# A change to a kernel

A Trainium2 kernel in raw Bass. Each change is traced through the code before it is run; then its result is given, and at the end why.

## The inputs

From the reference program:

~~~python
kernel_name = 'mk_conv_seq_d1_conv_nchw256_r2_a9ddb2'
~~~

The reference program's inputs, by name, type and shape:

~~~text
x: float32 [2, 128, 56, 56]
L0_conv_pos_w: float32 [128, 1, 3, 3]
L0_conv_pos_b: float32 [128]
L0_conv_n1_w: float32 [128]
L0_conv_n1_b: float32 [128]
L0_conv_n2_w: float32 [128]
L0_conv_n2_b: float32 [128]
L0_conv_wq_w: float32 [3, 128, 128]
L0_conv_wq_b: float32 [3, 128]
L0_conv_wk_w: float32 [3, 128, 128]
L0_conv_wk_b: float32 [3, 128]
L0_conv_wv_w: float32 [3, 128, 128]
L0_conv_wv_b: float32 [3, 128]
L0_conv_pj_w: float32 [3, 128, 128]
L0_conv_pj_b: float32 [3, 128]
L0_conv_s1_w: float32 [64, 128]
L0_conv_s1_b: float32 [64]
L0_conv_s2_w: float32 [1, 64]
L0_conv_s2_b: float32 [1]
L0_conv_g_w: float32 [3, 128]
L0_conv_g_b: float32 [3]
L0_conv_pin_w: float32 [512, 128]
L0_conv_dw_w: float32 [3, 3, 1, 512]
L0_conv_pout_w: float32 [128, 256]
~~~

## The kernel

This version passes the check below. Parts that the changes do not touch are left out, as marked.

~~~python
from contextlib import ExitStack
import numpy as np
import concourse.bass as bass
from concourse import mybir
F32 = mybir.dt.float32
BF16 = mybir.dt.bfloat16
U32 = mybir.dt.uint32
ALU = mybir.AluOpType
ACT = mybir.ActivationFunctionType
AX = mybir.AxisListType
ds = bass.ds
C = 128
IMAGES = 2
SIDE = 56
PIX = SIDE * SIDE
HEADS, DH = 8, 16
BLOCK = 8
# ... lines 18 to 24 left out
BANDS = SIDE // BLOCK
BAND = BLOCK * SIDE
SUBC = 7
SUB = BLOCK * SUBC
SUBS = SIDE // SUBC
TILE = 2 * SUB
TILES = SUBS // 2
KROWS = BLOCK + WIN - 1
KCOLS = SUBC + WIN - 1
HCOLS = (7, KCOLS - 7)
HKEYS = [n * KROWS for n in HCOLS]
KEYS = max(HKEYS)
KBAND = KROWS * PSIDE
TCOLS = 2 * SUBC + WIN - 1
PAIRS = HEADS // 2
VH = DH + 1
VROW = HEADS * VH
QUAD = 32
KC = 2 * NBLK + 2 * TOPK
SC = PAIRS * KC
TERMS = ((0, 0), (0, 1), (1, 0), (1, 1), (0, 2), (2, 0))
# ... lines 46 to 51 stand in the diff
WNAMES = ("wq0", "wq1", "wq2", "wk0", "wk1", "wk2", "wv0", "wv1", "wv2", "pj0", "pj1")
WCOL = {n: C * k for k, n in enumerate(WNAMES)}
WCOL["s1"] = C * len(WNAMES)
WCOL["pin"] = WCOL["s1"] + C // 2
WCOL["pout"] = WCOL["pin"] + 2 * HID
WCOL["pj2"] = WCOL["pout"] + HID
NW = WCOL["pj2"] + 2 * C
V_POSW, V_POSB, V_N1W, V_N1B, V_N2W, V_N2B, V_BQ, V_BK, V_DW, V_S1B, V_S2, V_GW = 0, 9, 10, 11, 12, 13, 14, 17, 20, 56, 57, 58
NV = 61
R_BV, R_GB, R_S2B, NR = 0, 3 * C, 3 * C + 3, 3 * C + 4
CI, CH, CVM, CIO, CM, CD, CG, CE = 0, 128, 136, 204, 205, 208, 336, 464
NC32 = CE + SC
TAPS = [(dy, dx) for dy in (-1, 0, 1) for dx in (-1, 0, 1)]
SIDE_TAPS = [t for t in range(9) if t != 4]
def shape_constants():
# ... lines 67 to 70 left out
        for rows, o in ((slice(e * NBLK, (e + 1) * NBLK), 0), (slice(2 * NBLK + e * TOPK, 2 * NBLK + (e + 1) * TOPK), 1)):
# ... lines 72 to 83 left out
    cq = np.zeros((32, SUBS, BLOCK, SUBC), np.float32)
    X, x = np.arange(PSIDE).reshape(-1, 1), np.arange(SIDE).reshape(SUBS, 1, SUBC)
# ... lines 86 to 88 left out
        cq[j] = np.where((j >= r) & (j < r + WIN), 0, -BIG)
        ck[14 + j] = X % 14 == j
        cq[14 + j] = np.where((j - x) % 14 < WIN, 0, -BIG)
    ck[28] = X % 28 < 6
    ck[29] = (X % 28 >= 14) & (X % 28 < 20)
    tile, rel = x // 14, x % 14
    cq[28] = np.where(tile % 2 == 0, np.where(rel >= 6, -BIG, 0), np.where(rel <= 7, -BIG, 0))
    cq[29] = np.where(tile % 2 == 1, np.where(rel >= 6, -BIG, 0), np.where(rel <= 7, -BIG, 0))
    ck[30:] = 1
# ... lines 98 to 104 stand in the diff
            return stack.enter_context(nc.sbuf_tensor(name, shape, dt))
        sems = {}
        def sem(name):
            if name not in sems:
                sems[name] = ctx.enter_context(nc.semaphore(name))
            return sems[name]
        q_dram = nc.dram_tensor("q_parts", [3, C, IMAGES, PIX], BF16, kind="Internal").ap()
        k_dram = nc.dram_tensor("k_parts", [3, C, IMAGES, BANDS * KBAND], BF16, kind="Internal").ap()
        v_dram = nc.dram_tensor("v_rows", [IMAGES, PSIDE, PSIDE, VROW], F32, kind="Internal").ap()
        v_flat = v_dram.rearrange("i r c v -> i (r c) v")
        PS = ctx.enter_context(nc.psum_tensor("banks", [128, 8, 512], F32))
# ... lines 116 to 122 left out
        meanw = sb("meanw", [128, 128])
        epsc = sb("epsc", [128, 1])
        X = sb("X", [128, IMAGES, PIX])
        G = sb("G", [TILE, IMAGES, BANDS, 12, 4])
        c1 = sb("c1", [128, 8])
# ... lines 128 to 175 left out
        with ExitStack() as s2:
# ... lines 177 to 179 left out
            MV = [sb(f"MV{n}", [35, TILE], BF16, s2) for n in range(2)]
            PC = [sb(f"PC{n}", [KC, PAIRS * TILE], F32, s2) for n in range(2)]
# ... lines 182 to 186 left out
        with ExitStack() as s3:
            K = [sb(f"K{m}", [128, HEADS * KBAND + 64], BF16, s3) for m in range(IMAGES)]
            Q = [sb(f"Q{m}", [128, HEADS, BAND], BF16, s3) for m in range(IMAGES)]
# ... lines 190 to 194 left out
            OB = [sb(f"OB{n}", [128, 2, BAND], F32, s3) for n in range(2)]
            RD = sb("RD", [128, 2, BAND], F32, s3)
            ON = [sb(f"ON{n}", [128, 2, BAND], F32, s3) for n in range(2)]
            yt = sb("yt", [128, BAND], F32, s3)
            stage = sb("stage", [128, KBAND + BAND], F32, s3)
# ... lines 200 to 211 stand in the diff
            return vec[0:p, col:col + n]
        LOADS = 6
# ... lines 214 to 227 left out
        def at(i, k, lag, per, total):
# ... lines 229 to 233 left out
            return per * i + (k - lag), i + turn, place
        def run_loop(eng, body, turns, tail):
            body(0, False)
            with eng.Fori(1, turns) as i:
                body(i, False)
            if tail:
# ... lines 240 to 246 stand in the diff
            jobs = [("A", k + LEAD)]
            if k % 4 == 3:
                jobs.append(("S", (k + 5) // 4))
            if k % 16 == 3:
                jobs.append(("D", (k - 19) // 16))
            if k % 16 == 9:
# ... lines 253 to 259 stand in the diff
        PAPER = sum(len(pa_jobs(k)) for k in range(WB))
        assert PAPER % 2 == 0
# ... lines 262 to 264 left out
        for q in range(-PRE, WB * (BANDS + 1)):
# ... lines 266 to 289 left out
        def window_places(i, kind):
            if kind == "head":
                return range(-PRE, 0)
            return range(0, NTAIL + 16) if kind == "tail" else range(0, WB)
        def run_window(eng, body):
            body(0, range(-PRE, WB))
            with eng.Fori(1, BANDS - 1) as i:
# ... lines 297 to 303 stand in the diff
            return per * i + n, t, r
        def kband(i, img):
            return (i, img)
        @block.sync
        def _(sp):
            sp.dma_start(X[:, 0, :], x[0]).then_inc(sem("x0_loaded"), 16)
            sp.dma_start(vec[:], vecs).then_inc(sem("loaded"), 16)
            sp.dma_start(W[:], wts).then_inc(sem("loaded"), 16)
            sp.dma_start(X[:, 1, :], x[1]).then_inc(sem("x1_loaded"), 16)
            sp.dma_start(row[:], rows).then_inc(sem("loaded"), 16)
            sp.dma_start(pjrow[:], pjb).then_inc(sem("loaded"), 16)
            sp.dma_start(cst[:], c32).then_inc(sem("loaded"), 16)
            for n, (m, which, at0, cols) in enumerate(pjobs):
                sp.wait_ge(sem("parts_ready"), n + 1)
                dst = (k_dram if which == "k" else q_dram)[:, :, m, at0:at0 + cols]
                sp.dma_start(dst.rearrange("t c n -> c t n"), pk[n % 2][:, :, 0:cols]).then_inc(sem(f"parts_stored{n % 2}"), 16)
            for n, (m, g, k) in enumerate(vjobs):
                sp.wait_ge(sem("v_ready"), n + 1)
                dst = v_flat[m, 496 * g:496 * g + 124 * k, :].rearrange("(t p) v -> p t v", p=124)
                sp.dma_start(dst, vst[n % 2][:, 0:k, :]).then_inc(sem(f"v_stored{n % 2}"), 16)
            sp.wait_ge(sem("c_added"), CT)
            for n in range(2):
                sp.wait_ge(sem(f"parts_stored{n}"), 16 * (NPJ // 2))
                sp.wait_ge(sem(f"v_stored{n}"), 16 * (NVJ // 2))
            sp.dma_start(stage[96:128, :], cmask).then_inc(sem("stage_loaded"), 16)
            def load_band(i, img):
# ... lines 330 to 332 left out
                for t, (a, b) in enumerate(TERMS):
                    sp.dma_start(kd[DH * t:DH * (t + 1), :, :], k_dram[b, :, img, kb].rearrange("(h d) n -> d h n", h=HEADS)).then_inc(done, 16)
                    sp.dma_start(Q[img][DH * t:DH * (t + 1), :, :], q_dram[a, :, img, qb].rearrange("(h d) n -> d h n", h=HEADS)).then_inc(done, 16)
            def body(i, ks):
# ... lines 337 to 343 stand in the diff
                            if k - 1 in smax:
                                before = smax[k - 1]
                            else:
                                before = jobs_before_turn(i) - 1
                            sp.wait_ge(sem("w_slot_read"), before + 1)
# ... lines 349 to 359 stand in the diff
                                c0 = SUBC * c + HCOLS[0] * h
                                src = v_dram[img, ds(t * BLOCK, KROWS), c0:c0 + HCOLS[h], :].rearrange("r c v -> c r v")
                                sp.dma_start(Vw[r % 4][0:HKEYS[h], h, :], src).then_inc(sem(f"w_values{r % 4}"), 16)
                    if k % 16 == 0:
                        nj = wjob(i, k // 16 + 1, 2, 2 * BANDS)
                        if nj is not None:
                            prev = wjob(i, k - 1)
                            if prev is not None:
                                sp.wait_ge(sem("w_scores"), prev[0] + 1)
                            load_band(nj[1], nj[2])
# ... lines 370 to 375 stand in the diff
                sp.dma_start(out[m, :, b * BAND:(b + 1) * BAND], zo[n % 2][:]).then_inc(sem(f"z_stored{n % 2}"), 16)
            for n in range(2):
                sp.wait_ge(sem(f"z_stored{n}"), 16 * (IMAGES * BANDS // 2))
        @block.gpsimd
        def _(pool):
            g = nc.gpsimd
            g.memset(ones[:], 1.0).then_inc(sem("consts"), 1)
            g.memset(meanw[:], 1.0 / C).then_inc(sem("consts"), 1)
            g.memset(epsc[:], EPS).then_inc(sem("consts"), 1)
# ... lines 385 to 408 left out
            g.memset(c1[:, 3:4], 0.0).then_inc(sem("w_zeroed"), 1)
            def w_body(i, ks):
                for k, kind, n, slot, before, last_use in pa_list(i, ks):
                    if kind == "D":
                        num, t, r = wjob(i, n, 2, 2 * BANDS)
                        pool.wait_ge(sem("w_slot_read"), before + 1)
                        if not (isinstance(num, int) and num < 2):
# ... lines 416 to 421 stand in the diff
            tr = nc.tensor.transpose
            ident = cst[:, CI:CI + 128]
            def bank(b, p=128, n=512, at0=0):
                return PS[0:p, b, at0:at0 + n]
# ... lines 426 to 429 left out
            mm(bank(0, 64, 98), w("s1", 64), blk2, start=True, stop=True).then_inc(sem("p_hid"), 1)
            for m in range(IMAGES):
                last = tr(bank(1, NBLK, C, C * m), blk[:, m, :], ident)
# ... lines 433 to 439 left out
            for m in range(IMAGES):
                last = mm(bank(2, C, TOPK, 8 * m), blkT[:, m, :], onehot[:, m, 0:TOPK], start=True, stop=True)
            last.then_inc(sem("p_ksel"), 1)
            pe.wait_ge(sem("rows_ready"), 2)
            for m in range(IMAGES):
# ... lines 445 to 448 left out
                for n, name in enumerate(("wv0", "wv1")):
                    mm(bank(1, KC, C, C * n), R[:, m, :], w(name), start=True, stop=False)
                    last = mm(bank(1, KC, C, C * n), ones[0:1, 0:KC], row[0:1, C * n:C * (n + 1)], start=False, stop=True)
# ... lines 452 to 506 left out
            def c_body(i, tail):
                for k in range(CLAG if tail else CB):
# ... lines 509 to 540 left out
                    if a:
# ... lines 542 to 546 left out
                        for j in range(PAIRS):
                            last = mm(bank(5, TILE, 68, 68 * j), PC[r % 2][:, TILE * j:TILE * (j + 1)], VB[img][:, j, :], start=True, stop=True)
# ... lines 549 to 575 left out
            def w_body(i, ks):
                lst = pa_list(i, ks)
                for k in ks:
# ... lines 579 to 582 left out
                    for _, kind, n, slot, before, last_use in mine:
                        if kind == "A":
# ... lines 585 to 590 left out
                            for e in range(2):
                                h = 2 * hp + e
                                last = mm(pslot(slot, TILE)[:, e, 0:KROWS * TCOLS], Q[img][0:SHIFT0, h, c * TILE:(c + 1) * TILE],
# ... lines 594 to 600 stand in the diff
                            tr(dst, wnb[r % 2][:].rearrange("p a h -> p (a h)"), identb[:]).then_inc(sem("w_slot"), 1)
                    jb = wjob(i, k)
                    if jb:
                        num, t, r = jb
                        img, q = divmod(r, STEPJ)
                        c, h2 = divmod(q, 2)
                        if q % 4 == 0:
                            tl = (num // 4) if isinstance(num, int) else (t * (WB // 4) + r // 4)
                            par = (r // 4) % 2
                            pe.wait_ge(sem(f"w_shift{par}"), (t * (WB // 8) + (r // 8) + 1) * 16)
                        if not (isinstance(num, int) and num < 2):
                            pe.wait_ge(sem("w_exp"), num - 1)
                        for h in range(HEADS):
                            first = h * KBAND + (SUBC * c + HCOLS[0] * h2) * KROWS
                            last = mm(PS[:, 4 + r % 2, h * SUB:(h + 1) * SUB], K[img][:, first:first + 128],
# ... lines 616 to 618 left out
                    if jb:
# ... lines 620 to 626 left out
                        for h in range(HEADS):
                            u, b = divmod(h, 4)
                            last = mm(PS[QUAD * b:QUAD * b + VH, 6 + s % 2, u * SUB:(u + 1) * SUB], Vw[s % 4][0:HKEYS[r % 2], r % 2, VH * h:VH * (h + 1)],
# ... lines 630 to 632 left out
                    for _, kind, n, slot, before, last_use in mine:
                        if kind == "D":
# ... lines 635 to 637 left out
                            for u in range(2):
                                last = mm(PS[:, 2 * slot + u, 0:BAND], cst[:, CD:CD + C], OB[r][:, u, :], start=True, stop=True)
                            last.then_inc(sem("w_slot"), 1)
                        if kind == "Y":
                            num, t, r = wjob(i, n, 2, 2 * BANDS)
                            pe.wait_ge(sem("w_norm"), num + 1)
                            slot_free(last_use)
                            for u in range(2):
# ... lines 646 to 684 stand in the diff
            act.wait_ge(sem("loaded"), 16 * 5)
            act.wait_ge(sem("p_hid"), 1)
            a(hs[:], PS[0:64, 0, 0:98], ACT.Gelu, bias=v(V_S1B, 1, 64)).then_inc(sem("hid"), 1)
            a(identb[:], cst[0:TILE, CI:CI + TILE], ACT.Copy).then_inc(sem("identb"), 1)
            for m in range(IMAGES):
                act.wait_ge(sem("conv_done"), m + 1)
                for b in range(BANDS):
                    src = FP[:, m, PAD + BLOCK * b:PAD + BLOCK * (b + 1), PAD:PAD + SIDE].rearrange("p r (s c) -> p s r c", c=SUBC)
                    dst = XT[:, m, b * BAND:(b + 1) * BAND].rearrange("p (s r c) -> p s r c", s=SUBS, c=SUBC)
                    a(dst, src, ACT.Copy).then_inc(sem("tile_order"), 1)
# ... lines 695 to 697 left out
            for n, (m, which, at0, cols) in enumerate(pjobs):
# ... lines 699 to 704 left out
                    act.wait_ge(sem("c1"), 3)
                bias = v(V_BK + 2) if which == "k" else c1[:, 2:3]
# ... lines 707 to 740 left out
            for m in range(IMAGES):
                kd = K[m][MASK0:128, 0:HEADS * KBAND].rearrange("p (h n) -> p h n", h=HEADS)
                a(kd, bc(stage[MASK0:128, 0:KBAND].unsqueeze(1), [32, HEADS, KBAND]), ACT.Copy).then_inc(sem("stacks"), 1)
                a(Q[m][MASK0:128, :, :], bc(stage[MASK0:128, KBAND:KBAND + BAND].unsqueeze(1), [32, HEADS, BAND]), ACT.Copy).then_inc(sem("stacks"), 1)
            def w_body(i, ks):
                for k in ks:
                    jb = wjob(i, k)
                    if jb:
                        num, t, r = jb
                        act.wait_ge(sem("w_scores"), num + 1)
                        if not (isinstance(num, int) and num < 4):
                            act.wait_ge(sem("w_products"), num - 3)
# ... lines 753 to 759 stand in the diff
                            act.wait_ge(sem("w_products"), 2 * num + 2)
                            if c == 0 and not (isinstance(num, int) and num < WB // 2):
                                act.wait_ge(sem("w_norm"), 2 * t + img - 1)
                            src = PS[:, 6 + r % 2, 0:2 * SUB].rearrange("p (u n) -> p u n", u=2)
                            a(OB[img][:, :, c * SUB:(c + 1) * SUB], src, ACT.Copy).then_inc(sem("w_out"), 1)
# ... lines 765 to 799 stand in the diff
            chain = [0]
            def link(ins):
                chain[0] += 1
                ins.then_inc(sem("v_chain"), 1)
                dve.wait_ge(sem("v_chain"), chain[0])
            dve.wait_ge(sem("loaded"), 16 * 5)
            ve.tensor_scalar(c1[:, 0:1], v(V_POSW + 4), 1.0, None, ALU.add).then_inc(sem("c1"), 1)
# ... lines 807 to 825 stand in the diff
                src = bs1[:, m, :, :].rearrange("p (y r) b -> p y b r", r=BLOCK)
                link(ve.tensor_reduce(blk[:, m, :].rearrange("p (y b) -> p y b", b=NBS), src, AX.X, ALU.add))
            ve.tensor_scalar(blk[:], blk[:], 1.0 / BLOCK ** 2, None, ALU.mult).then_inc(sem("blk_ready"), 1)
# ... lines 829 to 839 left out
            ve.tensor_scalar(gl[:, 0, 0:3], v(V_GW, 3), v(V_N1W), None, ALU.mult).then_inc(sem("c1"), 1)
            ve.memset(gl[:, 1, 3:4], 1.0 / C).then_inc(sem("c1"), 1)
# ... lines 842 to 851 left out
            for m in range(IMAGES):
# ... lines 853 to 856 left out
                for e in range(2):
                    for kk, o, n in ((k0, NBLK * e, NBLK), (k1, 2 * NBLK + TOPK * e, TOPK)):
                        last = ve.tensor_tensor(KM[:, :, o:o + n], bc(kk[:].unsqueeze(1), [128, PAIRS, n]), bc(hm[:, :, e:e + 1], [128, PAIRS, n]), ALU.mult)
# ... lines 860 to 933 left out
            def c_body(i, tail):
                for k in range(CLAG if tail else CB):
# ... lines 936 to 960 left out
                    if s:
# ... lines 962 to 977 left out
                        for ty in range(2):
                            o = oc[r % 2][:, C * ty:C * (ty + 1)].rearrange("p (j e d) -> p j e d", e=2, d=DH)
                            last = ve.tensor_tensor(o, pv[:, :, 32 * ty:32 * (ty + 1)].rearrange("p j (e d) -> p j e d", e=2),
# ... lines 981 to 983 left out
                    if s:
# ... lines 985 to 987 left out
                        xs = XT[:, img, ds(t * BAND + c * TILE, TILE)]
# ... lines 989 to 994 left out
            def w_body(i, ks):
                lst = pa_list(i, ks)
                for k in ks:
                    mine = [e for e in lst if e[0] == k]
                    def paj(kinds):
                        for _, kind, n, slot, before, last_use in mine:
# ... lines 1001 to 1003 left out
                            if kind == "A":
                                num, t, r = wjob(i, n)
                                tl, hp = divmod(r, 4)
                                if hp == 0 and not (isinstance(num, int) and num < 8):
                                    dve.wait_ge(sem("w_split"), t * (WB // 4) + tl - 1)
                                src = PS[0:TILE, 2 * slot:2 * slot + 2, 0:KROWS * TCOLS]
                                ve.tensor_reduce(wn[tl % 2][:, 2 * hp:2 * hp + 2], src, AX.X, ALU.max, negate=True).then_inc(sem("w_slot_read"), 1)
                                if hp == 3:
                                    dve.wait_ge(sem("w_slot_read"), before + 1)
                                    if not (isinstance(num, int) and num < 8):
                                        dve.wait_ge(sem("w_slot"), before - 5)
                                    ve.tensor_copy(wnb[tl % 2][:, 0, :], wn[tl % 2][:]).then_inc(sem("w_high"), 1)
# ... lines 1016 to 1022 stand in the diff
                                ve.tensor_copy(nT[r % 2][:], src).then_inc(sem("w_slot_read"), 1)
                            if kind == "D":
                                num, t, r = wjob(i, n, 2, 2 * BANDS)
# ... lines 1026 to 1028 left out
                            if kind == "Y":
                                num, t, r = wjob(i, n, 2, 2 * BANDS)
                                if not (isinstance(num, int) and num < 1):
                                    dve.wait_ge(sem("w_y"), num)
                                ve.tensor_tensor(yt[:], PS[:, 2 * slot, 0:BAND], GB[:, r, ds(t * BAND, BAND)], ALU.mult).then_inc(sem("w_slot_read"), 1)
                                o = X[:, r, ds(t * BAND, BAND)].rearrange("p (r s c) -> p s r c", s=SUBS, c=SUBC)
                                xs = XT[:, r, ds(t * BAND, BAND)].rearrange("p (s r c) -> p s r c", s=SUBS, c=SUBC)
                                dve.wait_ge(sem("w_slot_read"), before + 1)
# ... lines 1037 to 1080 stand in the diff
    from concourse.bass_utils import run_bass_kernel_spmd as _run
    a = {n.replace("L0_conv_", ""): np.ascontiguousarray(t) for n, t in inputs.items()}
    pj2 = np.zeros((4, QUAD, 2, C), np.float32)
    pj2[:, 0:DH] = a["pj_w"][2].T.reshape(2, 4, DH, C).transpose(1, 2, 0, 3)
    wts = np.concatenate(
        [a["wq_w"][0], a["wq_w"][1], a["wq_w"][2].T, a["wk_w"][0].T, a["wk_w"][1].T, a["wk_w"][2].T,
         a["wv_w"][0].T, a["wv_w"][1].T, a["wv_w"][2].T, a["pj_w"][0].T, a["pj_w"][1].T,
         a["s1_w"].T, a["pin_w"].T, a["pout_w"].T[0:C], a["pout_w"].T[C:], pj2.reshape(C, 2 * C)], 1)
    vecs = np.zeros((128, NV), np.float32)
# ... lines 1090 to 1092 left out
    vecs[:, V_BQ:V_BQ + 3] = a["wq_b"].T
    vecs[:, V_BK:V_BK + 3] = a["wk_b"].T
    for g in range(4):
        vecs[:, V_DW + 9 * g:V_DW + 9 * (g + 1)] = a["dw_w"].reshape(9, 2 * HID)[:, C * g:C * (g + 1)].T
    vecs[0:64, V_S1B] = a["s1_b"]
# ... lines 1098 to 1105 stand in the diff
    build(nc, out=out, **args)
    r = _run(nc, [{f"in_{n}": np.ascontiguousarray(t) for n, t in arrays.items()}], core_ids=[0])
    return r.results[0]["out_y"].reshape(_OUT)
~~~

## The check

Each version is built for the chip and then run in the instruction-level simulator with its race detector on. The run must end, and the outputs must be finite and agree with the reference within bounds. A version can fail by a data race, a semaphore race, a deadlock, NaN or inf, wrong values, a read of memory that it has not written, or a refusal by the build. The simulator fills memory that was never written with NaN and refuses most reads of bytes that still belong to an earlier tile.

## Change 1, to the kernel above

~~~diff
--- before.py
+++ after.py
@@ -46,6 +46,7 @@
 MASK0 = len(TERMS) * DH
 SHIFT0 = 126
 HID = 2 * C
+URING = 9
 SCALE = float(DH) ** -0.5
 EPS = 1e-6
 BIG = 2.0 ** 99
@@ -98,7 +99,7 @@
     return c, np.concatenate([ck.reshape(32, -1), cq.reshape(32, -1)], 1)
 def bc(ap, shape):
     return ap.broadcast_to(shape)
-def build(nc, x, wts, vecs, rows, pjb, c32, cmask, out):
+def build(nc, x, wts, vecs, rows, pjb, dwr, c32, cmask, out):
     ctx = ExitStack()
     with ctx:
         def sb(name, shape, dt=F32, stack=ctx):
@@ -200,12 +201,17 @@
         att.close()
         with ExitStack() as s4:
             T = [sb(f"T{n}", [128, PIX], F32, s4) for n in range(2)]
-            AC = [sb(f"AC{n}", [128, PIX], F32, s4) for n in range(2)]
-            U = [sb(f"U{n}", [128, PIX], F32, s4) for n in range(2)]
+            AC = [sb(f"AC{n}", [128, PIX], F32, s4) for n in range(3)]
+            U = [sb(f"U{n}", [128, URING, BAND], F32, s4) for n in range(2)]
+            YH = sb("YH", [128, IMAGES, SIDE + 2, SIDE + 2], BF16, s4)
+            YL = sb("YL", [128, IMAGES, SIDE + 2, SIDE + 2], BF16, s4)
+            WTH = sb("WTH", [128, 9, HID], BF16, s4)
+            WTL = sb("WTL", [128, 9, HID], BF16, s4)
             zc = [sb(f"zc{n}", [128, BAND], F32, s4) for n in range(2)]
             zq = [sb(f"zq{n}", [128, BAND], F32, s4) for n in range(2)]
             sd = [sb(f"sd{n}", [128, BAND], F32, s4) for n in range(2)]
             zo = [sb(f"zo{n}", [128, BAND], F32, s4) for n in range(2)]
+        WT = AC[2][:, 0:9 * HID].rearrange("p (t o) -> p t o", t=9)
         def w(name, n=C, off=0):
             return W[:, WCOL[name] + off:WCOL[name] + off + n]
         def v(col, n=1, p=128):
@@ -240,7 +246,7 @@
                 body(turns, True)
         STEPJ = 2 * SUBS
         WB = IMAGES * STEPJ
-        WT = WB * BANDS
+        WTOT = WB * BANDS
         NTAIL = 8
         LEAD = 10
         def pa_jobs(k):
@@ -253,7 +259,7 @@
                 jobs.append(("Y", (k - 25) // 16))
             return jobs
         PER = {"A": WB, "S": WB // 4, "D": WB // 16, "Y": WB // 16}
-        TOT = {"A": WT, "S": WT // 4, "D": WT // 16, "Y": WT // 16}
+        TOT = {"A": WTOT, "S": WTOT // 4, "D": WTOT // 16, "Y": WTOT // 16}
         def pa_real(kind, i, n):
             a = PER[kind] * i + n
             return 0 <= a < TOT[kind]
@@ -297,7 +303,15 @@
                 body(i, range(0, WB))
             body(BANDS - 1, range(0, WB))
             body(BANDS, range(0, 28))
-        def wjob(i, n, per=WB, total=WT):
+        ZB = IMAGES * BANDS
+        UNITS = 2 * ZB
+        PINS = {0: [(0, 0), (0, 1)], 6: [(1, 0)], 15: [(1, 1)]}
+        ACID = {(0, 0): 0, (0, 1): 1, (1, 0): 2, (1, 1): 0}
+        ZSTEP = {17 + z: z for z in range(BANDS)} | {UNITS - 3 + z: BANDS + z for z in range(3)}
+        ZLAST = BANDS + 3
+        ZSTEPS = ZB + 3
+        GELUS = {9: 0, 24: 1}
+        def wjob(i, n, per=WB, total=WTOT):
             if isinstance(i, int) and not 0 <= per * i + n < total:
                 return None
             t, r = turn_of(i, n, per)
@@ -337,7 +351,7 @@
                 smax = {k: before for k, kind, n, slot, before, last_use in pa_list(i, range(ks.start, ks.stop)) if kind == "S"}
                 for k in ks:
                     if k - 1 in smax or (k % 4 == 0 and k == ks.start):
-                        s = wjob(i, (k + 4) // 4, WB // 4, WT // 4)
+                        s = wjob(i, (k + 4) // 4, WB // 4, WTOT // 4)
                         if s is not None:
                             num, t, r = s
                             img, c = divmod(r, TILES)
@@ -349,11 +363,11 @@
                             dst = Q[img][SHIFT0:SHIFT0 + 2, :, c * TILE:(c + 1) * TILE]
                             sp.dma_start(dst, nT[r % 2][:]).then_inc(sem(f"w_shift{r % 2}"), 16)
                     if k % 2 == 0:
-                        s = wjob(i, k // 2 + 2, WB // 2, WT // 2)
+                        s = wjob(i, k // 2 + 2, WB // 2, WTOT // 2)
                         if s is not None:
                             num, t, r = s
                             img, c = divmod(r, SUBS)
-                            old = wjob(i, k // 2 - 2, WB // 2, WT // 2)
+                            old = wjob(i, k // 2 - 2, WB // 2, WTOT // 2)
                             if old is not None:
                                 sp.wait_ge(sem("w_products"), 2 * old[0] + 2)
                             for h in range(2):
@@ -370,6 +384,8 @@
             load_band(0, 0)
             sp.wait_ge(sem("stacks"), 4)
             run_window(sp, body)
+            sp.wait_ge(sem("w_y"), 2 * BANDS)
+            sp.dma_start(AC[2][:, 0:9 * HID], bc(dwr, [128, 9 * HID])).then_inc(sem("taps_loaded"), 16)
             for n in range(IMAGES * BANDS):
                 m, b = divmod(n, BANDS)
                 sp.wait_ge(sem("z_ready"), n + 1)
@@ -416,6 +432,18 @@
                             pool.wait_ge(sem("w_y"), num - 1)
                         g.tensor_tensor(ON[r][:], OB[r][:], RD[:], ALU.mult).then_inc(sem("w_norm"), 1)
             run_window(pool, w_body)
+            pool.wait_ge(sem("w_y"), 2 * BANDS)
+            for y in (YH, YL):
+                g.memset(y[:, :, 0:SIDE + 2:SIDE + 1, :], 0.0).then_inc(sem("y_border"), 1)
+                g.memset(y[:, :, 1:SIDE + 1, 0:SIDE + 2:SIDE + 1], 0.0).then_inc(sem("y_border"), 1)
+            for m in range(IMAGES):
+                for b in range(BANDS):
+                    xs = X[:, m, b * BAND:(b + 1) * BAND].rearrange("p (r c) -> p r c", c=SIDE)
+                    inner = slice(1 + BLOCK * b, 1 + BLOCK * (b + 1)), slice(1, 1 + SIDE)
+                    if m:
+                        g.tensor_copy(YH[:, m, inner[0], inner[1]], xs).then_inc(sem("y_high"), 1)
+                    pool.wait_ge(sem("y_high"), m * BANDS + b + 1)
+                    g.tensor_tensor(YL[:, m, inner[0], inner[1]], xs, YH[:, m, inner[0], inner[1]], ALU.subtract).then_inc(sem("y_low"), 1)
         @block.tensor
         def _(pe):
             mm = nc.tensor.matmul
@@ -594,7 +622,7 @@
                                           K[img][0:SHIFT0, h * KBAND + 14 * c * KROWS:h * KBAND + (14 * c + TCOLS) * KROWS], start=True, stop=True)
                             last.then_inc(sem("w_slot"), 1)
                         if kind == "S":
-                            num, t, r = wjob(i, n, WB // 4, WT // 4)
+                            num, t, r = wjob(i, n, WB // 4, WTOT // 4)
                             pe.wait_ge(sem("w_split"), num + 1)
                             slot_free(last_use)
                             dst = PS[0:2 * HEADS, 2 * slot, 0:TILE // 2].bitcast(BF16)
@@ -646,39 +674,54 @@
                                 last = mm(PS[:, 2 * slot, 0:BAND], w("pj2", C, C * u), ON[r][:, u, :], start=(u == 0), stop=(u == 1))
                             last.then_inc(sem("w_slot"), 1)
             run_window(pe, w_body)
+            pe.wait_ge(sem("w_y"), 2 * BANDS)
             job = 0
-            pe.wait_ge(sem("w_y"), 2 * BANDS)
-            for m in range(IMAGES):
-                for pair in range(2):
-                    for half in range(2):
-                        q = 4 * m + 2 * pair + half
-                        grp = pair + 2 * half
-                        for b in range(BANDS):
-                            if job >= 2:
-                                pe.wait_ge(sem("t_read"), job - 1)
-                            mm(bank(job % 2, C, BAND), w("pin", C, C * grp), X[:, m, b * BAND:(b + 1) * BAND], start=True, stop=True).then_inc(sem("t_proj"), 1)
-                            job += 1
-                pe.wait_ge(sem("hidden"), 2 * m + 2)
-                for b in range(BANDS):
-                    n = m * BANDS + b
-                    if n >= 2:
-                        pe.wait_ge(sem("z_sum"), n - 1)
+            def z_step(z):
+                if z < ZB:
+                    pe.wait_ge(sem("hidden"), 2 * z + 2)
+                    if z >= 2:
+                        pe.wait_ge(sem("z_sum"), z - 1)
                     for g2 in range(2):
-                        last = mm(bank(2 + n % 2, C, BAND), w("pout", C, C * g2), U[g2][:, b * BAND:(b + 1) * BAND], start=(g2 == 0), stop=(g2 == 1))
+                        last = mm(bank((5, 0)[z % 2], C, BAND), w("pout", C, C * g2), U[g2][:, z % URING, :], start=(g2 == 0), stop=(g2 == 1))
                     last.then_inc(sem("z_proj"), 1)
-            for n in range(IMAGES * BANDS + 1):
-                if n < IMAGES * BANDS:
-                    m, b = divmod(n, BANDS)
-                    pe.wait_ge(sem("z_sum"), n + 1)
-                    if n >= 2:
-                        pe.wait_ge(sem("z_centred"), n - 1)
-                    mm(bank(4 + n % 2, C, BAND), meanw[:], X[:, m, b * BAND:(b + 1) * BAND], start=True, stop=True).then_inc(sem("z_mean"), 1)
-                if n >= 1:
-                    q = n - 1
+                q = z - 1
+                if 0 <= q < ZB:
+                    m, b = divmod(q, BANDS)
+                    pe.wait_ge(sem("z_sum"), q + 1)
+                    if q >= 2:
+                        pe.wait_ge(sem("z_centred"), q - 1)
+                    mm(bank((6, 1)[q % 2], C, BAND), meanw[:], X[:, m, b * BAND:(b + 1) * BAND], start=True, stop=True).then_inc(sem("z_mean"), 1)
+                q = z - 2
+                if 0 <= q < ZB:
                     pe.wait_ge(sem("z_square"), q + 1)
-                    if q >= 2:
-                        pe.wait_ge(sem("z_std"), q - 1)
-                    mm(bank(6 + q % 2, C, BAND), meanw[:], zq[q % 2][:], start=True, stop=True).then_inc(sem("z_var"), 1)
+                    if q >= 1:
+                        pe.wait_ge(sem("z_std"), q)
+                    mm(bank(7, C, BAND), meanw[:], zq[q % 2][:], start=True, stop=True).then_inc(sem("z_var"), 1)
+            for u in range(UNITS):
+                for m, grp in PINS.get(u, []):
+                    for b in range(BANDS):
+                        if job >= 2:
+                            pe.wait_ge(sem("t_read"), job - 1)
+                        mm(bank(job % 2, C, BAND), w("pin", C, C * grp), X[:, m, b * BAND:(b + 1) * BAND], start=True, stop=True).then_inc(sem("t_proj"), 1)
+                        job += 1
+                n, grp = divmod(u, 2)
+                m, b = divmod(n, BANDS)
+                if u == 0:
+                    pe.wait_ge(sem("taps_split"), 2)
+                    pe.wait_ge(sem("y_border"), 4)
+                pe.wait_ge(sem("y_low"), m * BANDS + min(b + 2, BANDS))
+                if u >= 3:
+                    pe.wait_ge(sem("x2_read"), u - 2)
+                dst = bank(2 + u % 3, C, BAND).rearrange("p (r c) -> p r c", c=SIDE)
+                for t, (dy, dx) in enumerate(TAPS):
+                    for wp, yp in ((WTH, YH), (WTH, YL), (WTL, YH)):
+                        last = mm(dst, wp[:, t, C * grp:C * (grp + 1)], yp[:, m, BLOCK * b + 1 + dy:BLOCK * (b + 1) + 1 + dy, 1 + dx:1 + dx + SIDE],
+                                  start=(t == 0 and yp is YH and wp is WTH), stop=(t == 8 and wp is WTL))
+                last.then_inc(sem("x2_conv"), 1)
+                if u in ZSTEP:
+                    z_step(ZSTEP[u])
+            for z in range(ZLAST, ZSTEPS):
+                z_step(z)
         @block.scalar
         def _(act):
             a = nc.scalar.activation
@@ -753,7 +796,7 @@
                         kn = HKEYS[r % 2]
                         a(P[r % 4][0:kn, :], PS[0:kn, 4 + r % 2, 0:HEADS * SUB], ACT.Exp).then_inc(sem("w_exp"), 1)
                     if k % 2 == 0:
-                        s = wjob(i, k // 2 - 2, WB // 2, WT // 2)
+                        s = wjob(i, k // 2 - 2, WB // 2, WTOT // 2)
                         if s:
                             num, t, r = s
                             img, c = divmod(r, SUBS)
@@ -765,35 +808,58 @@
             run_window(act, w_body)
             job = 0
             act.wait_ge(sem("w_y"), 2 * BANDS)
-            for m in range(IMAGES):
-                for pair in range(2):
-                    for half in range(2):
-                        q = 4 * m + 2 * pair + half
-                        grp = pair + 2 * half
-                        if q >= 2:
-                            act.wait_ge(sem("conv2"), q - 1)
-                            act.wait_ge(sem("hidden"), q // 2 if half == 0 else (q - 1) // 2)
-                        for b in range(BANDS):
-                            act.wait_ge(sem("t_proj"), job + 1)
-                            cols = slice(b * BAND, (b + 1) * BAND)
-                            a(T[q % 2][:, cols], PS[:, job % 2, 0:BAND], ACT.Copy).then_inc(sem("t_full"), 1)
-                            a(AC[q % 2][:, cols], PS[:, job % 2, 0:BAND], ACT.Copy, scale=v(V_DW + 9 * grp + 4)).then_inc(sem("t_read"), 1)
-                            job += 1
-                        if half == 1:
-                            act.wait_ge(sem("conv2"), q)
-                            a(AC[0][:], AC[0][:], ACT.Gelu).then_inc(sem("gelu"), 1)
-            for n in range(IMAGES * BANDS + 1):
-                if n < IMAGES * BANDS:
-                    act.wait_ge(sem("z_centred"), n + 1)
-                    if n >= 2:
-                        act.wait_ge(sem("z_var"), n - 1)
-                    a(zq[n % 2][:], zc[n % 2][:], ACT.Square).then_inc(sem("z_square"), 1)
-                if n >= 1:
-                    q = n - 1
+            def z_step(z):
+                q = z - 1
+                if 0 <= q < ZB:
+                    act.wait_ge(sem("z_centred"), q + 1)
+                    if q >= 2:
+                        act.wait_ge(sem("z_var"), q - 1)
+                    a(zq[q % 2][:], zc[q % 2][:], ACT.Square).then_inc(sem("z_square"), 1)
+                q = z - 3
+                if 0 <= q < ZB:
+                    act.wait_ge(sem("z_scaled"), q + 1)
+                    if q >= 2:
+                        act.wait_ge(sem(f"z_stored{q % 2}"), 16 * (q // 2))
+                    a(zo[q % 2][:], sd[q % 2][:], ACT.Identity, bias=v(V_N2B)).then_inc(sem("z_ready"), 1)
+                q = z - 2
+                if 0 <= q < ZB:
                     act.wait_ge(sem("z_var"), q + 1)
                     if q >= 2:
-                        act.wait_ge(sem("z_rstd"), q - 1)
-                    a(sd[q % 2][:], PS[:, 6 + q % 2, 0:BAND], ACT.Sqrt, bias=epsc[:]).then_inc(sem("z_std"), 1)
+                        act.wait_ge(sem("z_ready"), q - 1)
+                    a(sd[q % 2][:], PS[:, 7, 0:BAND], ACT.Sqrt, bias=epsc[:]).then_inc(sem("z_std"), 1)
+            for u in range(UNITS):
+                for m, grp in PINS.get(u, []):
+                    ac = AC[ACID[m, grp]]
+                    if m == 1:
+                        act.wait_ge(sem("conv2"), 1 + grp)
+                    if (m, grp) == (1, 1):
+                        act.wait_ge(sem("hidden"), 2 * BANDS)
+                    for b in range(BANDS):
+                        act.wait_ge(sem("t_proj"), job + 1)
+                        cols = slice(b * BAND, (b + 1) * BAND)
+                        a(T[grp][:, cols], PS[:, job % 2, 0:BAND], ACT.Copy).then_inc(sem("t_full"), 1)
+                        if (m, grp) == (1, 0) and b == 0:
+                            act.wait_ge(sem("taps_split"), 2)
+                        a(ac[:, cols], PS[:, job % 2, 0:BAND], ACT.Copy, scale=v(V_DW + 9 * grp + 4)).then_inc(sem("t_read"), 1)
+                        job += 1
+                    if (m, grp) == (0, 0):
+                        act.wait_ge(sem("taps"), 1)
+                        a(WTH[:], WT, ACT.Copy).then_inc(sem("taps_high"), 1)
+                n, grp = divmod(u, 2)
+                act.wait_ge(sem("x2_conv"), u + 1)
+                if n >= URING:
+                    act.wait_ge(sem("z_proj"), n - URING + 1)
+                a(U[grp][:, n % URING, :], PS[:, 2 + u % 3, 0:BAND], ACT.Copy).then_inc(sem("x2_read"), 1)
+                if u in GELUS:
+                    m = GELUS[u]
+                    for grp in range(2):
+                        act.wait_ge(sem("conv2"), 2 * m + grp + 1)
+                        ac = AC[ACID[m, grp]]
+                        a(ac[:], ac[:], ACT.Gelu).then_inc(sem("gelu"), 1)
+                if u in ZSTEP:
+                    z_step(ZSTEP[u])
+            for z in range(ZLAST, ZSTEPS):
+                z_step(z)
         @block.vector
         def _(dve):
             ve = nc.vector
@@ -807,19 +873,19 @@
             ve.memset(gl[:], 0.0).then_inc(sem("c1"), 1)
             ve.tensor_scalar(c1[:, 2:3], v(V_BQ + 2), SCALE, None, ALU.mult).then_inc(sem("c1"), 1)
             dve.wait_ge(sem("c1"), 3)
-            def conv(src, dst, wcol, first):
-                for t in SIDE_TAPS:
-                    dy, dx = TAPS[t]
-                    ro, rn = max(0, -dy), SIDE - abs(dy)
-                    co, cn = max(0, -dx), SIDE - abs(dx)
-                    o = dst(ro, rn, co, cn)
-                    link(ve.scalar_tensor_tensor(out=o, in0=src(ro + dy, rn, co + dx, cn), scalar=v(wcol + t), in1=o, op0=ALU.mult, op1=ALU.add))
+            def tap(t, src, dst, wcol):
+                dy, dx = TAPS[t]
+                ro, rn = max(0, -dy), SIDE - abs(dy)
+                co, cn = max(0, -dx), SIDE - abs(dx)
+                o = dst(ro, rn, co, cn)
+                return ve.scalar_tensor_tensor(out=o, in0=src(ro + dy, rn, co + dx, cn), scalar=v(wcol + t), in1=o, op0=ALU.mult, op1=ALU.add)
             for m in range(IMAGES):
                 dve.wait_ge(sem(f"x{m}_loaded"), 16)
                 xi = X[:, m, :].rearrange("p (r c) -> p r c", c=SIDE)
                 inner = FP[:, m, PAD:PAD + SIDE, PAD:PAD + SIDE]
                 link(ve.tensor_scalar(inner, xi, c1[:, 0:1], v(V_POSB), ALU.mult, ALU.add))
-                conv(lambda r, rn, c, cn: xi[:, r:r + rn, c:c + cn], lambda r, rn, c, cn: inner[:, r:r + rn, c:c + cn], V_POSW, m)
+                for t in SIDE_TAPS:
+                    link(tap(t, lambda r, rn, c, cn: xi[:, r:r + rn, c:c + cn], lambda r, rn, c, cn: inner[:, r:r + rn, c:c + cn], V_POSW))
                 ve.tensor_reduce(bs1[:, m, :, :], inner.rearrange("p r (b c) -> p r b c", c=BLOCK), AX.X, ALU.add).then_inc(sem("conv_done"), 1)
             for m in range(IMAGES):
                 dve.wait_ge(sem("conv_done"), m + 1)
@@ -1016,7 +1082,7 @@
                                     dve.wait_ge(sem("w_high"), t * (WB // 4) + tl + 1)
                                     ve.tensor_tensor(wnb[tl % 2][:, 1, :], wn[tl % 2][:], wnb[tl % 2][:, 0, :], ALU.subtract).then_inc(sem("w_split"), 1)
                             if kind == "S":
-                                num, t, r = wjob(i, n, WB // 4, WT // 4)
+                                num, t, r = wjob(i, n, WB // 4, WTOT // 4)
                                 if not (isinstance(num, int) and num < 2):
                                     dve.wait_ge(sem(f"w_shift{r % 2}"), (t * (WB // 8) + r // 2) * 16)
                                 src = PS[0:2 * HEADS, 2 * slot, 0:TILE // 2].bitcast(BF16)
@@ -1037,44 +1103,67 @@
                                 ve.tensor_tensor(o, yt[:].rearrange("p (s r c) -> p s r c", s=SUBS, c=SUBC), xs, ALU.add).then_inc(sem("w_y"), 1)
                     paj("ASDY")
             run_window(dve, w_body)
-            cq = chain
-            for m in range(IMAGES):
-                for pair in range(2):
-                    for half in range(2):
-                        q = 4 * m + 2 * pair + half
-                        grp = pair + 2 * half
-                        dve.wait_ge(sem("t_read"), BANDS * (q + 1))
-                        dve.wait_ge(sem("t_full"), BANDS * (q + 1))
-                        ti = T[q % 2][:].rearrange("p (r c) -> p r c", c=SIDE)
-                        ai = AC[q % 2][:].rearrange("p (r c) -> p r c", c=SIDE)
-                        conv(lambda r, rn, c, cn: ti[:, r:r + rn, c:c + cn], lambda r, rn, c, cn: ai[:, r:r + rn, c:c + cn], V_DW + 9 * grp, m)
-                        ve.memset(c1[0:1, 0:1], 0.0).then_inc(sem("conv2"), 1)
-                    dve.wait_ge(sem("gelu"), 2 * m + pair + 1)
-                    if m and pair == 0:
-                        dve.wait_ge(sem("z_proj"), BANDS * m)
-                    ve.tensor_tensor(U[pair][:], AC[0][:], AC[1][:], ALU.mult).then_inc(sem("hidden"), 1)
-                for b in range(BANDS):
-                    n = m * BANDS + b
-                    dve.wait_ge(sem("z_proj"), n + 1)
+            dve.wait_ge(sem("w_y"), 2 * BANDS)
+            for b in range(BANDS):
+                xs = X[:, 0, b * BAND:(b + 1) * BAND].rearrange("p (r c) -> p r c", c=SIDE)
+                ve.tensor_copy(YH[:, 0, 1 + BLOCK * b:1 + BLOCK * (b + 1), 1:1 + SIDE], xs).then_inc(sem("y_high"), 1)
+            dve.wait_ge(sem("taps_loaded"), 16)
+            ve.tensor_tensor(WT, WT, bc(w("pin", HID, HID).unsqueeze(1), [128, 9, HID]), ALU.mult).then_inc(sem("taps"), 1)
+            dve.wait_ge(sem("taps_high"), 1)
+            dve.wait_ge(sem("taps"), 1)
+            ve.tensor_tensor(WTL[:], WT, WTH[:], ALU.subtract).then_inc(sem("taps_split"), 2)
+            def product(n):
+                m, b = divmod(n, BANDS)
+                dve.wait_ge(sem("gelu"), 2 * m + 2)
+                dve.wait_ge(sem("x2_read"), 2 * n + 2)
+                for grp in range(2):
+                    un = U[grp][:, n % URING, :]
+                    ve.tensor_tensor(un, AC[ACID[m, grp]][:, b * BAND:(b + 1) * BAND], un, ALU.mult).then_inc(sem("hidden"), 1)
+            def z_step(z):
+                if z < ZB:
+                    m, b = divmod(z, BANDS)
+                    dve.wait_ge(sem("z_proj"), z + 1)
                     xs = X[:, m, b * BAND:(b + 1) * BAND]
-                    ve.tensor_tensor(xs, PS[:, 2 + n % 2, 0:BAND], xs, ALU.add).then_inc(sem("z_sum"), 1)
-            for n in range(IMAGES * BANDS + 1):
-                if n < IMAGES * BANDS:
-                    m, b = divmod(n, BANDS)
-                    dve.wait_ge(sem("z_mean"), n + 1)
-                    if n >= 2:
-                        dve.wait_ge(sem("z_scaled"), n - 1)
-                    ve.tensor_tensor(zc[n % 2][:], X[:, m, b * BAND:(b + 1) * BAND], PS[:, 4 + n % 2, 0:BAND], ALU.subtract).then_inc(sem("z_centred"), 1)
-                if n >= 1:
-                    q = n - 1
+                    ve.tensor_tensor(xs, PS[:, (5, 0)[z % 2], 0:BAND], xs, ALU.add).then_inc(sem("z_sum"), 1)
+                q = z - 2
+                if 0 <= q < ZB:
                     dve.wait_ge(sem("z_std"), q + 1)
                     ve.reciprocal(sd[q % 2][:], sd[q % 2][:]).then_inc(sem("z_rstd"), 1)
                     dve.wait_ge(sem("z_rstd"), q + 1)
+                    dve.wait_ge(sem("z_centred"), q + 1)
+                    ve.scalar_tensor_tensor(out=sd[q % 2][:], in0=zc[q % 2][:], scalar=v(V_N2W), in1=sd[q % 2][:], op0=ALU.mult, op1=ALU.mult).then_inc(sem("z_scaled"), 1)
+                q = z - 1
+                if 0 <= q < ZB:
+                    m, b = divmod(q, BANDS)
+                    dve.wait_ge(sem("z_mean"), q + 1)
                     if q >= 2:
-                        dve.wait_ge(sem(f"z_stored{q % 2}"), 16 * (q // 2))
-                    ve.tensor_tensor(sd[q % 2][:], zc[q % 2][:], sd[q % 2][:], ALU.mult).then_inc(sem("z_scaled"), 1)
-                    dve.wait_ge(sem("z_scaled"), q + 1)
-                    ve.tensor_scalar(zo[q % 2][:], sd[q % 2][:], v(V_N2W), v(V_N2B), ALU.mult, ALU.add).then_inc(sem("z_ready"), 1)
+                        dve.wait_ge(sem("z_scaled"), q - 1)
+                        dve.wait_ge(sem("z_square"), q - 1)
+                    ve.tensor_tensor(zc[q % 2][:], X[:, m, b * BAND:(b + 1) * BAND], PS[:, (6, 1)[q % 2], 0:BAND], ALU.subtract).then_inc(sem("z_centred"), 1)
+            PRODUCTS = {0: [0, 1, 2], 1: [3], 3: [4], 5: [5], 7: [6]}
+            for q in range(2 * IMAGES):
+                m, grp = divmod(q, 2)
+                dve.wait_ge(sem("t_read"), BANDS * (q + 1))
+                dve.wait_ge(sem("t_full"), BANDS * (q + 1))
+                ti = T[grp][:].rearrange("p (r c) -> p r c", c=SIDE)
+                ai = AC[ACID[m, grp]][:].rearrange("p (r c) -> p r c", c=SIDE)
+                for n, t in enumerate(SIDE_TAPS):
+                    ins = tap(t, lambda r, rn, c, cn: ti[:, r:r + rn, c:c + cn], lambda r, rn, c, cn: ai[:, r:r + rn, c:c + cn], V_DW + 9 * grp)
+                    if n == len(SIDE_TAPS) - 1:
+                        ins.then_inc(sem("conv2"), 1)
+                    else:
+                        link(ins)
+                    step = 8 * grp + n
+                    if m:
+                        for p in PRODUCTS.get(step, []):
+                            product(p)
+                        if step >= 9:
+                            z_step(step - 9)
+            product(BANDS)
+            for z in range(BANDS, ZSTEPS):
+                if z + 1 < ZB:
+                    product(z + 1)
+                z_step(z)
 _OUT = (IMAGES, C, SIDE, SIDE)
 def kernel(**inputs):
     import concourse.bacc as _bacc
@@ -1098,8 +1187,9 @@
     vecs[0:64, V_S2] = a["s2_w"][0]
     vecs[:, V_GW:V_GW + 3] = a["g_w"].T
     rows = np.concatenate([a["wv_b"].reshape(-1), a["g_b"], a["s2_b"]])[None]
+    dwr = np.ascontiguousarray(a["dw_w"].reshape(9, 2 * HID)[:, HID:]).reshape(1, 9 * HID)
     c32, cmask = shape_constants()
-    arrays = {"x": a["x"].reshape(IMAGES, C, PIX), "wts": wts, "vecs": vecs, "rows": rows, "pjb": a["pj_b"], "c32": c32, "cmask": cmask}
+    arrays = {"x": a["x"].reshape(IMAGES, C, PIX), "wts": wts, "vecs": vecs, "rows": rows, "pjb": a["pj_b"], "dwr": dwr, "c32": c32, "cmask": cmask}
     nc = _bacc.Bacc("TRN2", target_bir_lowering=False, num_devices=1)
     args = {n: nc.dram_tensor(f"in_{n}", t.shape, mybir.dt.from_np(t.dtype), kind="ExternalInput").ap() for n, t in arrays.items()}
     out = nc.dram_tensor("out_y", (IMAGES, C, PIX), F32, kind="ExternalOutput").ap()
~~~

### Trace

1. Hunks in order.
- Constants: `URING = 9`; `build` takes `dwr`.
- s4: a third `AC`, `U` becomes a ring of 9 bands, plus `YH`, `YL`, `WTH`, `WTL`; `WT` is a view of `AC[2]`.
- The old `WT` count is renamed `WTOT`; the schedule tables `PINS`, `ACID`, `ZSTEP`, `GELUS` are added.
- SP: `wjob` renames, plus a DMA of `dwr` into `AC[2]` (`taps_loaded`).
- Pool: zero borders of `YH`/`YL` (`y_border`), the high part for image 1, the low part for both (`y_high`, `y_low`).
- PE: pins on banks 0/1, a 9-tap convolution on banks 2 to 4 (`x2_conv`), and `z_step` on banks 5/0, 6/1 and 7.
- ACT: pins, WTH copy, U ring copy, gelu, and its own `z_step`.
- DVE: `conv` becomes `tap`; taps product and split, `product`, and its own `z_step`, placed between taps.
- Host: `dwr` is built as (1, 2304).

2. Space. s4 was 89600 bytes per partition. Now T is 25088, AC 37632, U 32256, YH and YL 26912, WTH and WTL 9216, and the eight z buffers 14336, which makes 145440. With X (25088) and W (9984) that is 180512. The declarations deciding what else outlives `att.close()` are left out, so the total cannot be formed. Nothing printed puts it over the limit.

3. Do the s4 buffers alias live attention buffers? SP, Pool, PE, ACT and DVE each wait `w_y >= 2 * BANDS` before touching them. That count arrives with the last Y job on DVE, which depends on the last projection, norm and output copy. The reuse is ordered.

4. Taps. SP fills `AC[2][:, 0:2304]`; DVE waits `taps_loaded` 16 and multiplies by `w("pin", HID, HID)`, shape [128, 256] broadcast over 9. ACT waits `taps` 1 and writes WTH. DVE waits `taps_high` and writes WTL. ACT's first write to `AC[2]`, pin (1, 0) at b = 0, waits `taps_split` 2, and PE waits the same at u = 0. One instruction carries `.then_inc(sem("taps_split"), 2)`. The Trainium skill's overview lists increments of 1 for compute semaphores, so a build refusal is a small open risk. The value itself reaches 2 as the waits need.

5. YH and YL. `y_high` has two producers: DVE gives 1 to 7, Pool gives 8 to 14. Could Pool's increments meet an image 0 wait? Pool passes `y_high >= 7` before its first own increment, so the ranges do not mix. PE waits `y_low >= m * BANDS + min(b + 2, BANDS)`: for b = 0 that is 2, which covers halo row 8; for b = 6 it is 7. Borders are waited by `y_border` 4.

6. PSUM. Each unit's bank 2 + u % 3 is protected by `x2_read >= u - 2`: at u = 3 that is 1, the read of u = 0. The start flag is set only on t = 0 with WTH/YH, so the bank's bits are cleared once per group, as the Trainium skill's PSUM page wants. Bank 0 passes from pins to `z_step(1)` at u = 18. The convolution of u = 18 waits `x2_read >= 16`, the ACT read of u = 15, issued after all pins in ACT's FIFO. That closes the hand-over.

7. AC and U reuse. Pin (1, 1) overwrites `AC[0]` after `hidden >= 14`. DVE reaches products 0 to 6 by step 7 of q = 2, and product 6 needs `x2_read` 14, given by u = 13, before ACT's u = 15. No cycle there. The U ring: n = 9 at u = 18 waits `z_proj` 1, issued by PE at u = 17.

8. The z pipeline, whose three programs have different inner orders.
- PE, step z: project z, mean of z-1, variance of z-2.
- ACT, step z: square of z-1, ready of z-3, std of z-2.
- DVE, step z: sum of z, then scale of z-2, then centre of z-1.

Step 0: PE projects 0; DVE adds, `z_sum` = 1. ACT has nothing.

Step 1: PE projects 1 and writes mean 0, `z_mean` = 1. DVE adds 1 and centres 0, `z_centred` = 1. ACT passes `z_centred >= 1` and squares 0, `z_square` = 1; its std index is -1, so `z_std` stays 0.

9. Step 2, the first with all parts of PE and DVE. PE projects 2, writes mean 1 and, with `z_square >= 1`, variance 0: `z_var` = 1. DVE adds 2, then with q = 0 meets `dve.wait_ge(sem("z_std"), q + 1)`, which asks `z_std >= 1`. Centring of band 1, which would make `z_centred` 2, is below that wait.

ACT in `z_step(2)` begins with q = z - 1 = 1: `act.wait_ge(sem("z_centred"), q + 1)` asks `z_centred >= 2`. Its `ACT.Sqrt ... then_inc(sem("z_std"), 1)` for q = 0 is the last block of the same call.

10. Could anything else break the loop? `z_centred` is incremented only on DVE and `z_std` only on ACT; no printed line gives either elsewhere. ACT could have done the Sqrt of 0 earlier only in `z_step(1)`, where q = -1 is excluded. DVE could have centred band 1 earlier only in `z_step(1)`, where q = 0. Both queues run in order. So DVE waits for ACT's Sqrt 0, and ACT waits for DVE's centre 1.

11. Is step 2 reached? DVE calls `z_step(2)` at step 11 (q = 3, n = 3), after t_read 28, which the pins at u = 15 supply. ACT calls it at u = 19, and PE's `hidden >= 6` is long met. Both arrive on every schedule. PE then stalls soon after, for instance at `z_square >= 2` in `z_step(3)`, and SP never sees `z_ready`.

12. Weighing. The cycle of steps 9 and 10 does not depend on timing. The increment of 2 and the unseen space total are only possible faults, met at build. No race or wrong value precedes the stall in the printed lines. The forecast is a deadlock at the third z step.

Verdict before the run: it deadlocks (chance of passing: 3 in 100).

### Result

The version deadlocked.

~~~text
DeadlockException: Deadlock detected!
simulate(): machine quiescent with 9 timeline(s) still parked — deadlock:
  Core 0: DVE waits for ACT, ACT waits for DVE.
  The program has branches, so an instruction said to be still to come may never run.
  Core 0: DVE is stuck at I-9013 (Reciprocal, kernel.py:1131): z_std (Sem199) is 0 and must be >= 1. ACT I-6729 (Activation, kernel.py:829) would add 1, but comes 2 instructions after I-6727, where ACT is stuck; 13 more instructions would add to it.
  Core 0: ACT is stuck at I-6727 (Activation, kernel.py:817): z_centred (Sem198) is 1 and must be >= 2. DVE I-9018 (TensorTensor, kernel.py:1142) would add 1, but comes 3 instructions after I-9013, where DVE is stuck; 12 more instructions would add to it.
  Core 0: PE is stuck at I-5287 (EventSemaphore, just before kernel.py:699): z_square (Sem196) is 1 and must be >= 2. ACT I-6727 (Activation, kernel.py:817) would add 1, but ACT is stuck at it; 12 more instructions would add to it.
  Core 0: SP is stuck at I-710 (DMACopy, kernel.py:392): z_ready (Sem125) is 0 and must be >= 1. ACT I-6737 (Activation, kernel.py:823) would add 1, but comes 7 instructions after I-6727, where ACT is stuck; 13 more instructions would add to it.
  Core 0: PL is stuck at I-9203 (EventSemaphore, just after kernel.py:446): barrier_Pool_Acti
~~~

## Trying a fix

Step 9 found this: DVE's Reciprocal wants `z_std` 1 while ACT's Square, ahead of its Sqrt, wants `z_centred` 2. A repair must run Sqrt of band z-2 before Square of z-1; doing so on ACT matches its `z_ready` wait and leaves DVE's order intact.

~~~diff
--- before.py
+++ after.py
@@ -810,4 +810,10 @@
             act.wait_ge(sem("w_y"), 2 * BANDS)
             def z_step(z):
+                q = z - 2
+                if 0 <= q < ZB:
+                    act.wait_ge(sem("z_var"), q + 1)
+                    if q >= 2:
+                        act.wait_ge(sem("z_ready"), q - 1)
+                    a(sd[q % 2][:], PS[:, 7, 0:BAND], ACT.Sqrt, bias=epsc[:]).then_inc(sem("z_std"), 1)
                 q = z - 1
                 if 0 <= q < ZB:
@@ -822,10 +828,4 @@
                         act.wait_ge(sem(f"z_stored{q % 2}"), 16 * (q // 2))
                     a(zo[q % 2][:], sd[q % 2][:], ACT.Identity, bias=v(V_N2B)).then_inc(sem("z_ready"), 1)
-                q = z - 2
-                if 0 <= q < ZB:
-                    act.wait_ge(sem("z_var"), q + 1)
-                    if q >= 2:
-                        act.wait_ge(sem("z_ready"), q - 1)
-                    a(sd[q % 2][:], PS[:, 7, 0:BAND], ACT.Sqrt, bias=epsc[:]).then_inc(sem("z_std"), 1)
             for u in range(UNITS):
                 for m, grp in PINS.get(u, []):
~~~

In step z, the Sqrt of z-2 needs only PE's variance, fed by the Square of the step before, and `z_ready` z-3, which step z-1 supplies. DVE can then scale and centre. The moved Sqrt and the ready copy use different halves of `sd`, so no overwrite appears. No count or space changes. What remains is a wrong value or a race in the later z steps, which the stall hid; a pass is expected. Chance of passing: 88 in 100.

The patched version passed the check.

The pass confirms that step 2 and the later z steps now run with every wait kept; the patched version was not run on a chip. The patch cures the fault and leaves the change whole. It gives up the Square of z-1 and the ready copy of z-3 ahead of the Sqrt of z-2. "A repair must run Sqrt of band z-2 before Square" is too strong: by the code, DVE could instead centre z-1 before scaling z-2, untested.

## Why change 1 failed

The deciding rule comes from the code: semaphore waits inside in-order programs. Before the change, DVE's loop centred band n before it waited for the Sqrt of band n-1, and ACT squared band n before that Sqrt, so the two orders agreed. The change put DVE's wait for the Sqrt of band z-2 ahead of its centring of band z-1, while ACT kept its Square of z-1 ahead of that Sqrt. The Trainium skill's PSUM page calls the ScalarE and VectorE queues strict FIFO, so a chip would hang too; not run.

The trace in hindsight. The forecast was right. Step 9 decided it, with step 10 excluding an earlier Sqrt 0 or centring of band 1. Step 11's guess that PE would stall at `z_square >= 2` is also confirmed. Step 12's doubts about `then_inc(sem("taps_split"), 2)` and about the space total are settled for the build, since the program was built and reached the z steps; the patched version keeps both. Step 2 could not form the total because lines are left out, and said so.

To carry over. When a software pipeline is split into per-engine step functions that mix several indices, run the first step in which all parts are active. Check on each engine that an increment another engine waits for does not sit behind a wait for an increment which that other engine makes only after its own wait, directly or through further engines.
